# Second layer-norm apply moved from the Vector engine to the Scalar engine, with the start-up order of loads, first-tile work and PE warm-up rearranged

A Trainium2 kernel in raw Bass, reviewed for correctness before it was run.

## The reference

~~~python
import numpy as np
import jax
import jax.numpy as jnp
def _softmax(x, axis=-1):
    return jax.nn.softmax(x, axis=axis)
def _gelu(x):
    return jax.nn.gelu(x, approximate=True)
def _silu(x):
    return jax.nn.silu(x)
def _sigmoid(x):
    return jax.nn.sigmoid(x)
def _layernorm(x, axis=-1, eps=1e-05):
    m = jnp.mean(x, axis=axis, keepdims=True)
    v = jnp.var(x, axis=axis, keepdims=True)
    return (x - m) / jnp.sqrt(v + eps)
def _scatter_add(tgt, idx, src, axis=0):
    return tgt.at[idx].add(src)
def _segment_sum(src, seg, n):
    return jax.ops.segment_sum(src, seg, n)
kernel_name = 'mk_xattn_ffn_d1_seqx_r4_6b7252'
def setup_inputs(seed: int=0):
    np.random.seed(seed)
    _w = jnp.asarray
    def _rec_inputs():
        import jax
        import jax.numpy as jnp
        _rk = jax.random.key(seed)
        x = -0.000125 + 0.9999 * jax.random.normal(jax.random.fold_in(_rk, 1), (2, 512, 1024), jnp.float32)
        _lenS = 512 - jax.random.randint(jax.random.fold_in(_rk, 7), (2,), 0, max(1, 512 // 4) + 1, jnp.int32)
        _lenS2 = 1024 - jax.random.randint(jax.random.fold_in(_rk, 8), (2,), 0, max(1, 1024 // 4) + 1, jnp.int32)
        _ctx_4096P = jax.random.normal(jax.random.fold_in(_rk, 11), (2, 16, 1024), jnp.float32)
        _ctx_4096c = jax.random.dirichlet(jax.random.fold_in(_rk, 511), 0.3 * jnp.ones((16,), jnp.float32), (2, 1024))
        _ctx_4096t = jnp.einsum('bsk,bkd->bsd', _ctx_4096c, _ctx_4096P)
        _ctx_4096t = _ctx_4096t * jax.lax.rsqrt(jnp.mean(jnp.square(_ctx_4096t)) + 1e-12) * 0.953939
        ctx_4096 = -5.72187e-05 + 0.999849 * (_ctx_4096t + 0.3 * jax.random.normal(jax.random.fold_in(_rk, 611), (2, 1024, 1024), jnp.float32))
        return (x, ctx_4096)
    x, ctx_4096 = _rec_inputs()
    def _L0_xattn_setup():
        import jax, jax.numpy as jnp
        import numpy as np
        QMIN = 0.0
        QMAX = 255.0
        def fake_quant(x, scale, zp):
            s = scale.reshape(())
            z = zp.reshape(())
            q = jnp.clip(jnp.round(x / s + z), QMIN, QMAX)
            return (q - z) * s
        key = jax.random.key(seed)
        k1, k2 = jax.random.split(key)
        B, M, K, N = (4, 512, 1024, 1024)
        x1 = jax.random.normal(k1, (B, M, K), dtype=jnp.float32)
        x2 = jax.random.normal(k2, (B, K, N), dtype=jnp.float32)
        x1_scale = jnp.full((1,), 8.0 / 255.0, dtype=jnp.float32)
        x1_zp = jnp.full((1,), 128.0, dtype=jnp.float32)
        x2_scale = jnp.full((1,), 8.0 / 255.0, dtype=jnp.float32)
        x2_zp = jnp.full((1,), 128.0, dtype=jnp.float32)
        return {'x1': x1, 'x2': x2, 'x1_scale': x1_scale, 'x1_zp': x1_zp, 'x2_scale': x2_scale, 'x2_zp': x2_zp}
    _L0_xattn_all = _L0_xattn_setup()
    _L0_xattn_in = {k: v for k, v in _L0_xattn_all.items() if k in ('x1_scale', 'x1_zp', 'x2_scale', 'x2_zp')}
    del _L0_xattn_all
    def _L0_ffn_setup():
        import jax, jax.numpy as jnp
        import numpy as np
        B, S, D_IN, D_OUT = (2, 512, 1024, 1024)
        E, K, R = (8, 2, 16)
        SCALING = 32.0 / 16.0
        key = jax.random.key(seed)
        ks = jax.random.split(key, 6)
        x = jax.random.normal(ks[0], (B, S, D_IN), dtype=jnp.float32)
        gate_w = jax.random.normal(ks[1], (E, D_IN), dtype=jnp.float32) * 0.02
        base_w = jax.random.normal(ks[2], (D_OUT, D_IN), dtype=jnp.float32) * 0.02
        base_b = jax.random.normal(ks[3], (D_OUT,), dtype=jnp.float32) * 0.02
        lora_A = jax.random.normal(ks[4], (E, R, D_IN), dtype=jnp.float32) * 0.02
        lora_B = jax.random.normal(ks[5], (E, D_OUT, R), dtype=jnp.float32) * 0.02
        return {'x': x, 'gate_w': gate_w, 'base_w': base_w, 'base_b': base_b, 'lora_A': lora_A, 'lora_B': lora_B}
    _L0_ffn_all = _L0_ffn_setup()
    _L0_ffn_in = {k: v for k, v in _L0_ffn_all.items() if k in ('gate_w', 'base_w', 'base_b', 'lora_A', 'lora_B')}
    del _L0_ffn_all
    return {'x': x, 'ctx_4096': ctx_4096, 'L0_xattn_x1_scale': _L0_xattn_in['x1_scale'], 'L0_xattn_x1_zp': _L0_xattn_in['x1_zp'], 'L0_xattn_x2_scale': _L0_xattn_in['x2_scale'], 'L0_xattn_x2_zp': _L0_xattn_in['x2_zp'], 'L0_ffn_gate_w': _L0_ffn_in['gate_w'], 'L0_ffn_base_w': _L0_ffn_in['base_w'], 'L0_ffn_base_b': _L0_ffn_in['base_b'], 'L0_ffn_lora_A': _L0_ffn_in['lora_A'], 'L0_ffn_lora_B': _L0_ffn_in['lora_B']}
def reference(x, ctx_4096, L0_xattn_x1_scale, L0_xattn_x1_zp, L0_xattn_x2_scale, L0_xattn_x2_zp, L0_ffn_gate_w, L0_ffn_base_w, L0_ffn_base_b, L0_ffn_lora_A, L0_ffn_lora_B):
    import jax
    import jax.numpy as jnp
    def _L0_xattn_ref(x1, x2, x1_scale, x1_zp, x2_scale, x2_zp):
        import jax, jax.numpy as jnp
        import numpy as np
        QMIN = 0.0
        QMAX = 255.0
        def fake_quant(x, scale, zp):
            s = scale.reshape(())
            z = zp.reshape(())
            q = jnp.clip(jnp.round(x / s + z), QMIN, QMAX)
            return (q - z) * s
        q1 = fake_quant(x1, x1_scale, x1_zp)
        q2 = fake_quant(x2, x2_scale, x2_zp)
        return jnp.matmul(q1, q2)
    def _L0_ffn_ref(x, gate_w, base_w, base_b, lora_A, lora_B):
        import jax, jax.numpy as jnp
        import numpy as np
        B, S, D_IN, D_OUT = (2, 512, 1024, 1024)
        E, K, R = (8, 2, 16)
        SCALING = 32.0 / 16.0
        gate_logits = jnp.einsum('bsd,ed->bse', x, gate_w)
        weights, selected = jax.lax.top_k(gate_logits, K)
        weights = jax.nn.softmax(weights.astype(jnp.float32), axis=2).astype(x.dtype)
        result = jnp.einsum('bsd,od->bso', x, base_w) + base_b
        w_full = jnp.sum(jax.nn.one_hot(selected, E, dtype=x.dtype) * weights[..., None], axis=2)
        low = jnp.einsum('bsd,erd->ebsr', x, lora_A)
        lora_out = jnp.einsum('ebsr,eor,bse->bso', low, lora_B, w_full)
        result = result + SCALING * lora_out
        return result
    x = x + _L0_xattn_ref(_layernorm(x, axis=-1), ctx_4096, L0_xattn_x1_scale, L0_xattn_x1_zp, L0_xattn_x2_scale, L0_xattn_x2_zp)
    x = x + _L0_ffn_ref(_layernorm(x, axis=-1), L0_ffn_gate_w, L0_ffn_base_w, L0_ffn_base_b, L0_ffn_lora_A, L0_ffn_lora_B)
    return x
_drawn_inputs = setup_inputs
def setup_inputs(seed=0):
    import zlib
    import numpy as np
    out = dict(_drawn_inputs(seed))
    spreads = {}
    factors = {'L0_ffn_gate_w': 8.0, 'L0_ffn_base_b': 64.0, 'L0_ffn_lora_A': 8.0, 'L0_ffn_lora_B': 8.0}
    for name, (base, spread) in spreads.items():
        noise = np.random.default_rng([zlib.crc32(name.encode()), seed]).standard_normal(out[name].shape)
        drawn = base * np.exp(spread * noise) if base else spread * noise
        out[name] = jnp.asarray(drawn.astype(out[name].dtype))
    for name, factor in factors.items():
        out[name] = (out[name] * factor).astype(out[name].dtype)
    return out
~~~

## The kernel before

This version passed the check below.

Parts that the change does not touch are left out, as marked.

~~~python
from contextlib import ExitStack
import concourse.bass as bass
from concourse import mybir
F32 = mybir.dt.float32
F32R = mybir.dt.float32r
F16 = mybir.dt.float16
I16 = mybir.dt.int16
U16 = mybir.dt.uint16
U32 = mybir.dt.uint32
ALU = mybir.AluOpType
ACT = mybir.ActivationFunctionType
P = 128
HALF = 512
CENTRE = 128.0
QMAX = 255.0
EPS = 1e-5
SCALING = 2.0
RING = 4
QSLOTS = 3
POOL_SCALED = (2, 5)
ACT_X = (1, 2, 3)
WARM_UP = 20
def xattn_ffn(nc, x, ctx, scales, w_t, ag_t, b_t, base_b, out):
    NB, S, D = x.shape
    S2 = ctx.shape[1]
    TILES = NB * S // P
    TPB = S // P
    KT = D // P
    CT = S2 // P
    AG = ag_t.shape[1] // KT
    ER = b_t.shape[0]
    E = AG - ER
    R = ER // E
    assert ER == P and D == 2 * HALF and CT == KT and TPB == RING and TILES == 2 * TPB
    x_d = x.rearrange("b (t p) d -> (b t) p d", p=P)
    out_d = out.rearrange("b (t p) d -> (b t) p d", p=P)
# ... lines 37 to 39 left out
    def sb(name, shape, dt, at=None):
        size = mybir.dt.size(dt)
        for n in shape[1:]:
            size *= n
        where = place[0] if at is None else at
        if at is None:
            place[0] += (size + 31) // 32 * 32
        return nc.alloc_sbuf_tensor_at(name, shape, dt, offset=where)
    with ExitStack() as stack:
        def psum(name, shape, dt=F32):
            return stack.enter_context(nc.psum_tensor(name, shape, dt))
        def sem(name):
            return stack.enter_context(nc.semaphore(name))
# ... lines 53 to 85 left out
        q_ss = sb("q_ss", [P, 4], F32)
        eps = sb("eps", [P, 1], F32)
        ln_v = sb("ln_v", [P, 2, TILES], F32)
        stats = sb("stats", [P, 2, TILES, 2, 6], F32)
        mv = sb("mv", [P, 2, TILES, 2], F32)
        r0 = sb("r0", [P, 2, TILES], F32)
        r_v = sb("r_v", [P, 2, TILES], F32)
        r_h = sb("r_h", [P, 2, TILES], F32)
        rstd = sb("rstd", [P, 2, TILES], F32)
        qa = sb("qa", [P, TILES], F32)
        qn = sb("qn", [P, TILES], F32)
        qb = sb("qb", [P, TILES], F32)
        rowsum = sb("rowsum", [P, TILES], F32)
        rowfix = sb("rowfix", [P, TILES], F32)
        low_g = sb("low_g", [P, AG], F32)
        top = sb("top", [P, 8], F32)
        top_i = sb("top_i", [P, 8], U32)
        ex = sb("ex", [P, 1], F32)
        den = sb("den", [P, 1], F32)
        w0 = sb("w0", [P, 1], F32)
        hot = sb("hot", [P, 2, E], F32)
        assert place[0] <= nc.sbuf_usable_end
        ps_even = [psum(f"ps_even{h}", [P, HALF]) for h in range(2)]
        ps_odd = [psum(f"ps_odd{h}", [P, HALF]) for h in range(2)]
        ps_att = [psum(f"ps_att{h}", [P, HALF]) for h in range(2)]
# ... lines 111 to 113 left out
        def att_bank(t):
            return ps_odd if t == 1 else ps_even if t == 2 else ps_att
        def y_bank(t, g):
            return ps_g if (t, g) == (0, 1) else ps_t
        ps_th = ps_t[:, :].bitcast(F16)
        low_t = ps_g[:, HALF - P:HALF]
        x0_rest = sem("x0_rest")
        x_in = [sem(f"x_in{t}") for t in range(TILES)]
        spare_in = [sem(f"spare_in{k}") for k in range(TPB)]
        ring_in = [sem(f"ring_in{r}") for r in range(RING)]
        w_in = [sem(f"w_in{k}") for k in range(KT)]
        ag_in = sem("ag_in")
        b_in = sem("b_in")
        q_loaded = sem("q_loaded")
        stored = sem("stored")
        consts = sem("consts")
        q_ready = sem("q_ready")
        ss_ready = sem("ss_ready")
        dve_step = sem("dve_step")
        pool_step = sem("pool_step")
        var_ready = [sem(f"var_ready{i}") for i in range(2)]
        logv_ready = [sem(f"logv_ready{i}") for i in range(2)]
        r0_ready = [sem(f"r0_ready{i}") for i in range(2)]
        qb_ready = sem("qb_ready")
        qx_ready = [sem(f"qx_ready{t}") for t in range(TILES)]
        c1_ready = sem("c1_ready")
        c1t_psum = sem("c1t_psum")
        c1t_in = {t: sem(f"c1t_in{t}") for t in range(TPB, TILES)}
        c1t_ready = sem("c1t_ready")
        rowsum_ready = sem("rowsum_ready")
        rowfix_ready = sem("rowfix_ready")
        cact_ready = sem("cact_ready")
        cpool_ready = sem("cpool_ready")
        c2_ready = sem("c2_ready")
        csum_ready = sem("csum_ready")
        colsum_psum = sem("colsum_psum")
        zfix_ready = sem("zfix_ready")
        zfix_added = {t: sem(f"zfix_added{t}") for t in range(2, TILES)}
        x1_first = sem("x1_first")
        att_done = sem("att_done")
        att_taken = sem("att_taken")
        y_ready = sem("y_ready")
        bias_added = [sem(f"bias_added{t}") for t in range(TILES)]
        yt_psum = sem("yt_psum")
        yhi_ready = sem("yhi_ready")
        ylo_ready = sem("ylo_ready")
# ... lines 160 to 177 left out
        def context_raw(k):
            return x_sb[:, TPB + k, :] if k < TPB else ring[:, k % RING, :]
        def context_landed(eng, k):
            if k < TPB:
                eng.wait_ge(spare_in[k], 16)
            else:
                eng.wait_ge(ring_in[k % RING], 16 * (k // RING))
        def context_scaled(eng, k):
            if k in POOL_SCALED:
                eng.wait_ge(cpool_ready, POOL_SCALED.index(k) + 1)
            else:
                eng.wait_ge(cact_ready, act_scaled.index(k) + 1)
        def rows_of(part, t, k):
# ... lines 191 to 193 left out
        def _(sp):
            def load_x(t):
                if t >= TPB:
                    context_scaled(sp, t - TPB)
                if t == 0:
                    for h in range(2):
                        cols = slice(h * HALF, (h + 1) * HALF)
                        sp.dma_start(x_sb[:, 0, cols], x_d[0][:, cols]).then_inc(x_in[0] if h == 0 else x0_rest, 16)
                    return
                if t == TPB:
                    for i in range(2, TPB):
                        sp.wait_ge(zfix_added[i], 16)
                if t == 1:
                    sp.wait_ge(consts, 4 + E)
                sp.dma_start(x_sb[:, t, :], x_d[t]).then_inc(x_in[t], 16)
            def load_context(k):
                if k == 1:
                    sp.wait_ge(consts, 4 + E)
                if k < TPB:
                    sp.dma_start(context_raw(k), ctx_d[k]).then_inc(spare_in[k], 16)
                    return
                if k >= 2 * RING:
                    context_scaled(sp, k - RING)
                sp.dma_start(context_raw(k), ctx_d[k]).then_inc(ring_in[k % RING], 16)
            def transpose_c1(t):
                sp.wait_ge(c1_ready, t + 1)
                sp.wait_ge(att_done, t - 3)
                sp.dma_start(c1t[:, t % 4], c1[:, t % 4, :], transpose=True).then_inc(c1t_in[t], 16)
            def load_ag():
                sp.dma_start(ag_raw[:, :], ag_t).then_inc(ag_in, 16)
            def load_w(k):
                sp.dma_start(w_raw[:, k, :], w_d[k]).then_inc(w_in[k], 16)
            def load_b():
                sp.dma_start(b_raw[:, :], b_t).then_inc(b_in, 16)
            def store(t, h):
                cols = slice(h * HALF, (h + 1) * HALF)
                sp.wait_ge(out_ready, 2 * t + h + 1)
                sp.dma_start(out_d[t][:, cols], x_sb[:, t, cols]).then_inc(stored, 16)
            load_x(0)
            for k in range(0, 2):
                load_x(k + 1)
                load_context(k)
            for k in range(2, 7):
                load_context(k)
            load_x(3)
            load_context(7)
            load_context(8)
            load_b()
            load_w(0)
            load_ag()
            for k in range(1, 8):
                load_w(k)
            load_x(4)
            for k in range(9, 15):
                load_context(k)
            for k in range(5, 8):
                load_x(k)
            load_context(15)
            store(0, 0)
            transpose_c1(4)
            transpose_c1(5)
            transpose_c1(6)
            transpose_c1(7)
            store(0, 1)
            store(1, 0)
# ... lines 259 to 270 left out
            store(7, 1)
            sp.wait_ge(stored, 32 * TILES)
        @block.gpsimd
        def _(pool):
            steps = [0]
            def chain(ins):
                steps[0] += 1
                ins.then_inc(pool_step, 1)
                pool.wait_ge(pool_step, steps[0])
            pool.memset(eps[:, :], EPS).then_inc(consts, 1)
            chain(pool.memset(ident_f[:, :], 0.0))
            pool.affine_select(out=ident_f[:, :], in_=ident_f[:, :], compare_op=ALU.not_equal, fill=1.0, base=0,
                               pattern=[[-1, P]], channel_multiplier=1).then_inc(consts, 1)
            pool.wait_ge(consts, 2)
            pool.tensor_copy(ident_h[:, :], ident_f[:, :]).then_inc(consts, 1)
            pool.memset(ones[:, :], 1.0).then_inc(consts, 1)
            for e in range(E):
                pool.memset(iota[:, e:e + 1], float(e)).then_inc(consts, 1)
            def scale_context(k):
                pool.wait_ge(q_ready, 1)
# ... lines 291 to 293 left out
                pool.tensor_scalar(qc[:, k % QSLOTS, :], context_raw(k), q_rec[:, 2:3], q_in[:, 3:4],
                                   ALU.mult, ALU.add).then_inc(cpool_ready, 1)
            def add_zfix(t):
                pool.wait_ge(zfix_ready, 2 * (t // TPB) + 2)
                pool.wait_ge(qx_ready[t], 1)
                pool.dma_start(x_sb[:, t, :], zfix[:, :], accum_op=ALU.add).then_inc(zfix_added[t], 16)
            def add_bias(t):
                pool.wait_ge(y_ready, t + 1)
                if t == 0:
                    pool.wait_ge(w_in[KT - 1], 16)
# ... lines 304 to 316 left out
        def _(act):
            def first_guess(ln, t):
                act.wait_ge(var_ready[ln], t + 1)
                act.activation(ln_v[:, ln, t:t + 1], mv[:, ln, t, 1:2], ACT.Ln,
                               bias=eps[:, :]).then_inc(logv_ready[ln], 1)
                act.wait_ge(logv_ready[ln], t + 1)
                act.activation(r0[:, ln, t:t + 1], ln_v[:, ln, t:t + 1], ACT.Exp,
                               scale=-0.5).then_inc(r0_ready[ln], 1)
            def scale_context(k):
                act.wait_ge(q_ready, 1)
# ... lines 327 to 329 left out
                act.activation(qc[:, k % QSLOTS, :], context_raw(k), ACT.Relu, bias=q_in[:, 3:4],
                               scale=q_rec[:, 2:3]).then_inc(cact_ready, 1)
            def scale_x(t):
                act.wait_ge(qb_ready, t + 1)
                if t >= 2:
                    act.wait_ge(c1_ready, t - 1)
                act.activation(qx[:, t % 2, :], x_sb[:, t, :], ACT.Relu, bias=qb[:, t:t + 1],
                               scale=qa[:, t:t + 1]).then_inc(qx_ready[t], 1)
            def take_c1t(t):
                act.wait_ge(c1t_psum, t + 1)
                act.activation(c1t[:, t].rearrange("p k m -> p (k m)"), ps_th, ACT.Copy,
                               bias=-CENTRE if t == 0 else 0.0).then_inc(c1t_ready, 1)
            def zero_point_row(t):
                act.wait_ge(c1_ready, t + 1)
                act.activation(junk[:, :], c1[:, t % 4, :], ACT.Copy, bias=-CENTRE if t == 0 else 0.0,
                               accum_out=rowsum[:, t:t + 1]).then_inc(rowsum_ready, 1)
                if t == 0:
# ... lines 347 to 349 left out
            def zero_point_columns(b):
                act.wait_ge(colsum_psum, b + 1)
                if b == 0:
                    act.wait_ge(ss_ready, 1)
                else:
                    act.wait_ge(x1_first, 2)
                    for t in range(2, TPB):
                        act.wait_ge(zfix_added[t], 16)
                for h in range(2):
                    act.activation(zfix[:, h * HALF:(h + 1) * HALF], ps_even[h][:, :], ACT.Identity, bias=ssdd,
                                   scale=ssd1).then_inc(zfix_ready, 1)
            def split_w_hi(k):
                act.wait_ge(w_in[k], 16)
                act.activation(w_hi[:, k, :], w_raw[:, k, :], ACT.Copy).then_inc(whi_ready, 1)
            def split_b_hi():
                act.wait_ge(b_in, 16)
                act.activation(b_hi[:, :], b_raw[:, :], ACT.Copy).then_inc(bhi_ready, 1)
            def split_ag_hi():
                act.wait_ge(ag_in, 16)
                act.activation(ag[:, :, 0, :], ag_raw[:, :].rearrange("p (k n) -> p k n", k=KT),
                               ACT.Copy).then_inc(ag_hi_ready, 1)
            def split_y_hi(t, g):
                act.wait_ge(yt_psum, 2 * t + g + 1)
                if t >= 2:
                    act.wait_ge(ffn_done, t - 1)
                if t == 1:
                    act.wait_ge(ag_ready, 1)
                act.activation(yt[:, t % 2, 0, 4 * g:4 * g + 4, :].rearrange("p k m -> p (k m)"), y_bank(t, g)[:, :],
                               ACT.Copy).then_inc(yhi_ready, 1)
            def exp_gate(t):
                act.wait_ge(top_ready, t + 1)
                act.activation(ex[:, :], top[:, 0:1], ACT.Exp, bias=top[:, 1:2], scale=-1.0).then_inc(ex_ready, 1)
            def split_low_hi(t):
                act.wait_ge(lowt_psum, t + 1)
# ... lines 384 to 387 left out
            act.preload_act_table_set("natural_log_exp_and_others")
            act.wait_ge(consts, 1)
            first_guess(0, 0)
            first_guess(0, 1)
# ... lines 392 to 396 left out
            scale_context(3)
            scale_context(4)
            take_c1t(1)
            scale_context(6)
            scale_context(7)
            first_guess(0, 3)
            scale_x(2)
            zero_point_columns(0)
            scale_x(3)
            take_c1t(2)
            take_c1t(3)
            first_guess(1, 0)
            split_w_hi(0)
            split_ag_hi()
            split_b_hi()
            split_y_hi(0, 0)
            split_w_hi(1)
            split_y_hi(0, 1)
            split_w_hi(2)
            first_guess(1, 1)
            for k in range(3, 6):
                split_w_hi(k)
            split_y_hi(1, 0)
            split_w_hi(6)
            split_w_hi(7)
            split_y_hi(1, 1)
            first_guess(1, 2)
            scale_context(8)
            exp_gate(0)
            scale_context(9)
            zero_point_row(0)
            split_low_hi(0)
            exp_gate(1)
            zero_point_row(1)
            first_guess(0, 4)
            split_y_hi(2, 0)
            split_y_hi(2, 1)
            scale_context(10)
            scale_context(11)
            split_low_hi(1)
            scale_x(4)
            scale_context(12)
            scale_context(13)
            first_guess(1, 3)
            exp_gate(2)
            scale_context(14)
            scale_context(15)
            zero_point_row(2)
            split_y_hi(3, 0)
            split_low_hi(2)
            zero_point_row(3)
            zero_point_columns(1)
            first_guess(0, 5)
            first_guess(0, 6)
            first_guess(0, 7)
            split_y_hi(3, 1)
            scale_x(5)
            exp_gate(3)
            split_low_hi(3)
            first_guess(1, 4)
            scale_x(7)
            split_y_hi(4, 0)
            scale_x(6)
            split_y_hi(4, 1)
            first_guess(1, 5)
            zero_point_row(4)
            zero_point_row(5)
            split_y_hi(5, 0)
            exp_gate(4)
            split_low_hi(4)
            split_y_hi(5, 1)
            first_guess(1, 6)
            split_y_hi(6, 0)
            zero_point_row(6)
            split_y_hi(6, 1)
            exp_gate(5)
            split_low_hi(5)
            first_guess(1, 7)
            exp_gate(6)
            split_y_hi(7, 0)
            split_low_hi(6)
            split_y_hi(7, 1)
            exp_gate(7)
            split_low_hi(7)
            zero_point_row(7)
        @block.vector
        def _(dve):
            steps = [0]
            def chain(ins):
                steps[0] += 1
                ins.then_inc(dve_step, 1)
                dve.wait_ge(dve_step, steps[0])
            def quant_reciprocals():
                dve.wait_ge(q_loaded, 16)
                chain(dve.reciprocal(q_rec[:, :], q_in[:, :]))
                dve.tensor_scalar(q_d[:, :], q_in[:, :], -1.0, CENTRE, ALU.mult, ALU.add).then_inc(q_ready, 1)
            def quant_constants():
                dve.wait_ge(q_ready, 1)
                chain(dve.tensor_scalar(ss, q_in[:, 0:1], q_in[:, 2:3], None, ALU.mult))
                chain(dve.tensor_scalar(ssd1, ss, q_d[:, 1:2], None, ALU.mult))
                chain(dve.tensor_scalar(ssd2, ss, q_d[:, 3:4], None, ALU.mult))
                dve.tensor_scalar(ssdd, ssd1, q_d[:, 3:4], float(S2), ALU.mult, ALU.mult).then_inc(ss_ready, 1)
            def variance(ln, t):
                if ln == 0:
                    dve.wait_ge(x_in[t], 16)
                elif t < 2:
                    dve.wait_ge(x1_first, t + 1)
                else:
                    dve.wait_ge(att_taken, 2 * t + 2)
                dve.bn_stats(stats[:, ln, t, 0, :], x_sb[:, t, 0:HALF]).then_inc(dve_step, 1)
                steps[0] += 1
                if ln == 0 and t == 0:
                    dve.wait_ge(x0_rest, 16)
                chain(dve.bn_stats(stats[:, ln, t, 1, :], x_sb[:, t, HALF:D]))
                dve.bn_aggr(mv[:, ln, t, :], stats[:, ln, t, :, :].rearrange("p a b -> p (a b)")).then_inc(var_ready[ln], 1)
            def sharpen(ln, t):
                g = r0[:, ln, t:t + 1]
                dve.wait_ge(r0_ready[ln], t + 1)
                chain(dve.tensor_scalar(r_v[:, ln, t:t + 1], mv[:, ln, t, 1:2], EPS, g, ALU.add, ALU.mult))
                chain(dve.tensor_scalar(r_h[:, ln, t:t + 1], r_v[:, ln, t:t + 1], g, -0.5, ALU.mult, ALU.mult))
                chain(dve.tensor_scalar(rstd[:, ln, t:t + 1], r_h[:, ln, t:t + 1], 1.5, g, ALU.add, ALU.mult))
            def x_constants(t):
                sharpen(0, t)
                if t == 0:
                    dve.wait_ge(q_ready, 1)
                if t == 0:
                    chain(dve.tensor_scalar(qa[:, t:t + 1], rstd[:, 0, t:t + 1], q_rec[:, 0:1], None, ALU.mult))
                    dve.tensor_scalar(qb[:, t:t + 1], mv[:, 0, t, 0:1], qa[:, t:t + 1], q_in[:, 1:2],
                                      ALU.mult, ALU.subtract).then_inc(qb_ready, 1)
                    return
                chain(dve.tensor_scalar(qn[:, t:t + 1], rstd[:, 0, t:t + 1], q_rec[:, 0:1], -1.0, ALU.mult, ALU.mult))
                dve.tensor_scalar(qa[:, t:t + 1], rstd[:, 0, t:t + 1], q_rec[:, 0:1], None,
                                  ALU.mult).then_inc(dve_step, 1)
                steps[0] += 1
                dve.tensor_scalar(qb[:, t:t + 1], mv[:, 0, t, 0:1], qn[:, t:t + 1], q_in[:, 1:2],
                                  ALU.mult, ALU.add).then_inc(qb_ready, 1)
            def scale_first_x():
                dve.wait_ge(qb_ready, 1)
                dve.wait_ge(dve_step, steps[0])
                dve.tensor_scalar(qx[:, 0, :], x_sb[:, 0, :], qa[:, 0:1], qb[:, 0:1],
                                  ALU.mult, ALU.subtract).then_inc(qx_ready[0], 1)
            def cut_x(t):
                dve.wait_ge(qx_ready[t], 1)
                if t >= 4:
                    dve.wait_ge(c1t_psum, t - 3)
                    dve.wait_ge(rowsum_ready, t - 3)
                if t == 0:
# ... lines 544 to 554 left out
            def add_attention(t):
                dve.wait_ge(att_done, t + 1)
                if t == 0:
                    dve.wait_ge(ss_ready, 1)
                elif t > 1:
                    dve.wait_ge(zfix_added[t], 16)
                for h in range(2):
                    cols = slice(h * HALF, (h + 1) * HALF)
                    dve.scalar_tensor_tensor(out=x_sb[:, t, cols], in0=att_bank(t)[h][:, :], scalar=ss,
                                             in1=x_sb[:, t, cols], op0=ALU.mult, op1=ALU.add).then_inc(att_taken, 1)
            def add_zfix(t):
                dve.wait_ge(zfix_ready, 2)
                dve.wait_ge(att_taken, 2 * t + 2)
                dve.tensor_tensor(x_sb[:, t, :], x_sb[:, t, :], zfix[:, :], ALU.add).then_inc(x1_first, 1)
            def sum_context(k):
                a = c2[:, 0, :] if k == 1 else csum[:, :]
                if k > 1:
                    dve.wait_ge(csum_ready, k - 1)
                dve.wait_ge(c2_ready, CT + k + 1)
                dve.tensor_tensor(csum[:, :], a, c2[:, k, :], ALU.add).then_inc(csum_ready, 1)
            def normalise_x1(t):
                sharpen(1, t)
                if t >= 1:
                    dve.wait_ge(yt_psum, 2 * t)
                dve.tensor_scalar(y[:, :], x_sb[:, t, :], mv[:, 1, t, 0:1], rstd[:, 1, t:t + 1],
                                  ALU.subtract, ALU.mult).then_inc(y_ready, 1)
            def split_y_lo(t, g):
                dve.wait_ge(yhi_ready, 2 * t + g + 1)
                ks = slice(4 * g, 4 * g + 4)
                dve.tensor_tensor(yt[:, t % 2, 1, ks, :].rearrange("p k m -> p (k m)"), y_bank(t, g)[:, :],
                                  yt[:, t % 2, 0, ks, :].rearrange("p k m -> p (k m)").bitcast(F32),
                                  ALU.subtract).then_inc(ylo_ready, 1)
            def split_w_lo(k):
                dve.wait_ge(whi_ready, k + 1)
                dve.tensor_tensor(w_lo[:, k, :], w_raw[:, k, :], w_hi[:, k, :].bitcast(F32),
                                  ALU.subtract).then_inc(wlo_ready, 1)
            def split_b_lo():
                dve.wait_ge(bhi_ready, 1)
                dve.tensor_tensor(b_lo[:, :], b_raw[:, :], b_hi[:, :].bitcast(F32),
                                  ALU.subtract).then_inc(blo_ready, 1)
            def split_ag_lo():
                dve.wait_ge(ag_hi_ready, 1)
                dve.tensor_tensor(ag[:, :, 1, :], ag_raw[:, :].rearrange("p (k n) -> p k n", k=KT),
                                  ag[:, :, 0, :].bitcast(F32), ALU.subtract).then_inc(ag_ready, 1)
            def top_logits(t):
                dve.wait_ge(ag_done, t + 1)
# ... lines 601 to 605 left out
            def weigh_low(t):
                dve.wait_ge(top_ready, t + 1)
                chain(dve.max_index(top_i[:, :], top[:, :], low_g[:, ER:AG]))
                dve.wait_ge(ex_ready, t + 1)
                chain(dve.tensor_scalar(den[:, :], ex[:, :], 1.0, 1.0 / SCALING, ALU.add, ALU.mult))
                dve.reciprocal(w0[:, :], den[:, :]).then_inc(dve_step, 1)
                steps[0] += 1
                chain(dve.scalar_tensor_tensor(out=hot[:, 0, :], in0=iota[:, :], scalar=top_i[:, 1:2],
                                               in1=ex[:, :].broadcast_to([P, E]), op0=ALU.is_equal, op1=ALU.mult))
                chain(dve.scalar_tensor_tensor(out=hot[:, 1, :], in0=iota[:, :], scalar=top_i[:, 0:1],
                                               in1=hot[:, 0, :], op0=ALU.is_equal, op1=ALU.add))
                if t >= 1:
                    dve.wait_ge(lowt_psum, t)
                dve.scalar_tensor_tensor(out=low_w[:, :].rearrange("p (e r) -> p e r", e=E),
                                         in0=low_g[:, 0:ER].rearrange("p (e r) -> p e r", e=E), scalar=w0[:, :],
                                         in1=hot[:, 1, :].unsqueeze(2).broadcast_to([P, E, R]),
                                         op0=ALU.mult, op1=ALU.mult).then_inc(loww_ready, 1)
            def split_low_lo(t):
                dve.wait_ge(lthi_ready, t + 1)
                dve.tensor_tensor(lt_lo[:, :], low_t, lt_hi[:, :].bitcast(F32), ALU.subtract).then_inc(ltlo_ready, 1)
            def finish_tile(t):
                dve.wait_ge(bias_added[t], 16)
                dve.wait_ge(rowfix_ready, t + 1)
                for h in range(2):
                    dve.wait_ge(ffn_done if h else ffn_half, t + 1)
                    cols = slice(h * HALF, (h + 1) * HALF)
                    dve.scalar_tensor_tensor(out=x_sb[:, t, cols], in0=ffn_bank[t % 2][h][:, :],
                                             scalar=rowfix[:, t:t + 1], in1=x_sb[:, t, cols],
                                             op0=ALU.add, op1=ALU.add).then_inc(out_ready, 1)
            quant_reciprocals()
            variance(0, 0)
            quant_constants()
            x_constants(0)
            variance(0, 1)
            scale_first_x()
            cut_x(0)
            variance(0, 2)
            cut_context(0)
            x_constants(1)
            cut_context(1)
            cut_x(1)
            cut_context(2)
            x_constants(2)
            for k in range(3, 6):
                cut_context(k)
            variance(0, 3)
            cut_context(6)
            cut_context(7)
            x_constants(3)
            cut_x(2)
            add_attention(0)
            add_zfix(0)
            cut_x(3)
            variance(1, 0)
            add_attention(1)
            normalise_x1(0)
            add_zfix(1)
            variance(1, 1)
            split_y_lo(0, 0)
            split_ag_lo()
            split_y_lo(0, 1)
            normalise_x1(1)
            split_w_lo(0)
            split_b_lo()
            split_w_lo(1)
            add_attention(2)
            split_y_lo(1, 0)
            variance(1, 2)
            top_logits(0)
            split_w_lo(2)
            split_w_lo(3)
            split_y_lo(1, 1)
            normalise_x1(2)
            weigh_low(0)
            top_logits(1)
            for k in range(4, 8):
                split_w_lo(k)
            split_low_lo(0)
            weigh_low(1)
            variance(0, 4)
            finish_tile(0)
            split_y_lo(2, 0)
            x_constants(4)
            cut_context(8)
            cut_context(9)
# ... lines 691 to 694 left out
            split_low_lo(1)
            add_attention(3)
            variance(1, 3)
            cut_context(11)
            sum_context(3)
            cut_x(4)
            cut_context(12)
            top_logits(2)
            sum_context(4)
            weigh_low(2)
            cut_context(13)
            cut_context(14)
            normalise_x1(3)
            cut_context(15)
            finish_tile(1)
            sum_context(5)
            sum_context(6)
            split_y_lo(3, 0)
            sum_context(7)
            split_low_lo(2)
            variance(0, 5)
            variance(0, 6)
            variance(0, 7)
            x_constants(5)
            x_constants(6)
            split_y_lo(3, 1)
            top_logits(3)
            cut_x(5)
            weigh_low(3)
            add_attention(4)
            variance(1, 4)
            x_constants(7)
            normalise_x1(4)
            finish_tile(2)
            split_y_lo(4, 0)
            split_low_lo(3)
            add_attention(5)
            cut_x(6)
            split_y_lo(4, 1)
            variance(1, 5)
            cut_x(7)
            finish_tile(3)
            normalise_x1(5)
            top_logits(4)
            weigh_low(4)
            split_y_lo(5, 0)
            split_y_lo(5, 1)
            split_low_lo(4)
            add_attention(6)
            variance(1, 6)
            normalise_x1(6)
            split_y_lo(6, 0)
            split_y_lo(6, 1)
            finish_tile(4)
            top_logits(5)
            weigh_low(5)
            add_attention(7)
            split_low_lo(5)
            variance(1, 7)
            normalise_x1(7)
            top_logits(6)
            weigh_low(6)
            finish_tile(5)
            split_y_lo(7, 0)
            split_low_lo(6)
            split_y_lo(7, 1)
            top_logits(7)
            weigh_low(7)
            split_low_lo(7)
            finish_tile(6)
            finish_tile(7)
        @block.tensor
        def _(pe):
            t_bank_free = [None]
            def wait_t_bank():
                if t_bank_free[0] is not None:
                    pe.wait_ge(*t_bank_free[0])
            def warm_up():
                for _i in range(WARM_UP):
                    pe.matmul(ps_g[:, :], ones[:, :], ones[:, :].unsqueeze(1).broadcast_to([P, HALF // P, P]),
                              start=True, stop=True)
            def keep_warm(n):
                for _i in range(n):
                    pe.matmul(ps_g[:, :], ones[:, :], ones[:, :].unsqueeze(1).broadcast_to([P, HALF // P, P]),
                              start=True, stop=True)
            def transpose_c1(t):
                wait_t_bank()
                pe.wait_ge(c1_ready, t + 1)
                for k in range(KT):
                    ins = pe.transpose(ps_th[:, k * P:(k + 1) * P], c1[:, t % 4, k * P:(k + 1) * P], ident_h[:, :])
                ins.then_inc(c1t_psum, 1)
                t_bank_free[0] = (c1t_ready, t + 1)
            def transpose_y(t, g):
                if y_bank(t, g) is ps_t:
                    wait_t_bank()
                pe.wait_ge(y_ready, t + 1)
                for k in range(4 * g, 4 * g + 4):
                    ins = pe.transpose(y_bank(t, g)[:, (k % 4) * P:(k % 4 + 1) * P], y[:, k * P:(k + 1) * P], ident_f[:, :])
                ins.then_inc(yt_psum, 1)
                if y_bank(t, g) is ps_t:
                    t_bank_free[0] = (ylo_ready, 2 * t + g + 1)
            def attention(t, k):
                pe.wait_ge(c2_ready, CT * (t // TPB) + k + 1)
                if k == 0:
                    if t < TPB:
                        pe.wait_ge(c1t_ready, t + 1)
                    else:
                        pe.wait_ge(c1t_in[t], 16)
                    if t == 2:
# ... lines 804 to 878 left out
            def transpose_low(t):
                pe.wait_ge(loww_ready, t + 1)
                if t == 0:
                    pe.wait_ge(top_ready, 2)
                else:
                    pe.wait_ge(ltlo_ready, t)
                pe.transpose(low_t, low_w[:, :], ident_f[:, :]).then_inc(lowt_psum, 1)
            def lora(t, h):
                if h == 0:
                    pe.wait_ge(ltlo_ready, t + 1)
                    if t == 0:
                        pe.wait_ge(blo_ready, 1)
                cols = slice(h * HALF, (h + 1) * HALF)
                bank = ffn_bank[t % 2][h][:, :]
                pe.matmul(bank, lt_hi[:, :], b_hi[:, cols], start=False, stop=False)
                pe.matmul(bank, lt_hi[:, :], b_lo[:, cols], start=False, stop=False)
                ins = pe.matmul(bank, lt_lo[:, :], b_hi[:, cols], start=False, stop=True)
                ins.then_inc(ffn_done if h else ffn_half, 1)
            pe.wait_ge(consts, 4)
            warm_up()
            keep_warm(14)
            transpose_c1(0)
            keep_warm(10)
            column_sums_first(0)
            column_sums_first(1)
            attention(0, 0)
            transpose_c1(1)
            attention(0, 1)
            attention(0, 2)
            for k in range(2, 6):
                column_sums_first(k)
            for k in range(3, 6):
                attention(0, k)
            attention(1, 0)
            column_sums_first(6)
# ... lines 914 to 1064 left out
_SCALES = ("L0_xattn_x1_scale", "L0_xattn_x1_zp", "L0_xattn_x2_scale", "L0_xattn_x2_zp")
def kernel(**inputs):
# ... lines 1067 to 1084 left out
    aps = {name: nc.dram_tensor(name, a.shape, _mybir.dt.from_np(a.dtype), kind="ExternalInput").ap()
           for name, a in laid.items()}
    out = nc.dram_tensor("out_x", x.shape, _mybir.dt.float32, kind="ExternalOutput").ap()
# ... lines 1088 to 1092 left out
~~~

## The change

The change takes the full-width normalisation of x1 off the busy Vector engine. DVE now computes the per-row constant `nmr = -mean * rstd` in `y_constants`, and ScalarE produces `y` with one Identity activation, `scale=rstd` and `bias=nmr`, handed over through the new semaphore `norm_ready`. The start is also tightened: the first x tile runs straight through statistics, scale and cut in `first_tile`. Context and weight loads are reordered so that early tiles arrive first, and the warm-up matmuls are paced by real progress semaphores.

~~~diff
--- before.py
+++ after.py
@@ -18,9 +18,9 @@
 RING = 4
 QSLOTS = 3
 POOL_SCALED = (2, 5)
 ACT_X = (1, 2, 3)
-WARM_UP = 20
+WARM_UP = 14
 def xattn_ffn(nc, x, ctx, scales, w_t, ag_t, b_t, base_b, out):
     NB, S, D = x.shape
     S2 = ctx.shape[1]
     TILES = NB * S // P
@@ -94,8 +94,9 @@
         rstd = sb("rstd", [P, 2, TILES], F32)
         qa = sb("qa", [P, TILES], F32)
         qn = sb("qn", [P, TILES], F32)
         qb = sb("qb", [P, TILES], F32)
+        nmr = sb("nmr", [P, TILES], F32)
         rowsum = sb("rowsum", [P, TILES], F32)
         rowfix = sb("rowfix", [P, TILES], F32)
         low_g = sb("low_g", [P, AG], F32)
         top = sb("top", [P, 8], F32)
@@ -134,8 +135,9 @@
         var_ready = [sem(f"var_ready{i}") for i in range(2)]
         logv_ready = [sem(f"logv_ready{i}") for i in range(2)]
         r0_ready = [sem(f"r0_ready{i}") for i in range(2)]
         qb_ready = sem("qb_ready")
+        norm_ready = sem("norm_ready")
         qx_ready = [sem(f"qx_ready{t}") for t in range(TILES)]
         c1_ready = sem("c1_ready")
         c1t_psum = sem("c1t_psum")
         c1t_in = {t: sem(f"c1t_in{t}") for t in range(TPB, TILES)}
@@ -202,14 +204,16 @@
                     return
                 if t == TPB:
                     for i in range(2, TPB):
                         sp.wait_ge(zfix_added[i], 16)
-                if t == 1:
-                    sp.wait_ge(consts, 4 + E)
+                if t == 2:
+                    sp.wait_ge(x0_rest, 16)
                 sp.dma_start(x_sb[:, t, :], x_d[t]).then_inc(x_in[t], 16)
             def load_context(k):
-                if k == 1:
+                if k == 0:
                     sp.wait_ge(consts, 4 + E)
+                elif k == 1:
+                    sp.wait_ge(x0_rest, 16)
                 if k < TPB:
                     sp.dma_start(context_raw(k), ctx_d[k]).then_inc(spare_in[k], 16)
                     return
                 if k >= 2 * RING:
@@ -229,21 +233,25 @@
                 cols = slice(h * HALF, (h + 1) * HALF)
                 sp.wait_ge(out_ready, 2 * t + h + 1)
                 sp.dma_start(out_d[t][:, cols], x_sb[:, t, cols]).then_inc(stored, 16)
             load_x(0)
-            for k in range(0, 2):
-                load_x(k + 1)
-                load_context(k)
-            for k in range(2, 7):
-                load_context(k)
+            load_context(0)
+            load_x(1)
+            load_context(1)
+            load_context(2)
+            load_context(3)
+            load_x(2)
+            load_context(4)
+            load_context(5)
             load_x(3)
+            load_context(6)
             load_context(7)
-            load_context(8)
-            load_b()
             load_w(0)
             load_ag()
             for k in range(1, 8):
                 load_w(k)
+            load_b()
+            load_context(8)
             load_x(4)
             for k in range(9, 15):
                 load_context(k)
             for k in range(5, 8):
@@ -367,8 +375,14 @@
             def split_ag_hi():
                 act.wait_ge(ag_in, 16)
                 act.activation(ag[:, :, 0, :], ag_raw[:, :].rearrange("p (k n) -> p k n", k=KT),
                                ACT.Copy).then_inc(ag_hi_ready, 1)
+            def normalise_x1(t):
+                act.wait_ge(norm_ready, t + 1)
+                if t >= 1:
+                    act.wait_ge(yt_psum, 2 * t)
+                act.activation(y[:, :], x_sb[:, t, :], ACT.Identity, bias=nmr[:, t:t + 1],
+                               scale=rstd[:, 1, t:t + 1]).then_inc(y_ready, 1)
             def split_y_hi(t, g):
                 act.wait_ge(yt_psum, 2 * t + g + 1)
                 if t >= 2:
                     act.wait_ge(ffn_done, t - 1)
@@ -405,23 +419,26 @@
             scale_x(3)
             take_c1t(2)
             take_c1t(3)
             first_guess(1, 0)
+            normalise_x1(0)
             split_w_hi(0)
             split_ag_hi()
             split_b_hi()
             split_y_hi(0, 0)
             split_w_hi(1)
             split_y_hi(0, 1)
             split_w_hi(2)
             first_guess(1, 1)
+            normalise_x1(1)
             for k in range(3, 6):
                 split_w_hi(k)
             split_y_hi(1, 0)
             split_w_hi(6)
             split_w_hi(7)
             split_y_hi(1, 1)
             first_guess(1, 2)
+            normalise_x1(2)
             scale_context(8)
             exp_gate(0)
             scale_context(9)
             zero_point_row(0)
@@ -437,8 +454,9 @@
             scale_x(4)
             scale_context(12)
             scale_context(13)
             first_guess(1, 3)
+            normalise_x1(3)
             exp_gate(2)
             scale_context(14)
             scale_context(15)
             zero_point_row(2)
@@ -453,26 +471,30 @@
             scale_x(5)
             exp_gate(3)
             split_low_hi(3)
             first_guess(1, 4)
+            normalise_x1(4)
             scale_x(7)
             split_y_hi(4, 0)
             scale_x(6)
             split_y_hi(4, 1)
             first_guess(1, 5)
+            normalise_x1(5)
             zero_point_row(4)
             zero_point_row(5)
             split_y_hi(5, 0)
             exp_gate(4)
             split_low_hi(4)
             split_y_hi(5, 1)
             first_guess(1, 6)
+            normalise_x1(6)
             split_y_hi(6, 0)
             zero_point_row(6)
             split_y_hi(6, 1)
             exp_gate(5)
             split_low_hi(5)
             first_guess(1, 7)
+            normalise_x1(7)
             exp_gate(6)
             split_y_hi(7, 0)
             split_low_hi(6)
             split_y_hi(7, 1)
@@ -571,14 +593,12 @@
                 if k > 1:
                     dve.wait_ge(csum_ready, k - 1)
                 dve.wait_ge(c2_ready, CT + k + 1)
                 dve.tensor_tensor(csum[:, :], a, c2[:, k, :], ALU.add).then_inc(csum_ready, 1)
-            def normalise_x1(t):
+            def y_constants(t):
                 sharpen(1, t)
-                if t >= 1:
-                    dve.wait_ge(yt_psum, 2 * t)
-                dve.tensor_scalar(y[:, :], x_sb[:, t, :], mv[:, 1, t, 0:1], rstd[:, 1, t:t + 1],
-                                  ALU.subtract, ALU.mult).then_inc(y_ready, 1)
+                dve.tensor_scalar(nmr[:, t:t + 1], mv[:, 1, t, 0:1], rstd[:, 1, t:t + 1], -1.0,
+                                  ALU.mult, ALU.mult).then_inc(norm_ready, 1)
             def split_y_lo(t, g):
                 dve.wait_ge(yhi_ready, 2 * t + g + 1)
                 ks = slice(4 * g, 4 * g + 4)
                 dve.tensor_tensor(yt[:, t % 2, 1, ks, :].rearrange("p k m -> p (k m)"), y_bank(t, g)[:, :],
@@ -631,15 +651,17 @@
                     cols = slice(h * HALF, (h + 1) * HALF)
                     dve.scalar_tensor_tensor(out=x_sb[:, t, cols], in0=ffn_bank[t % 2][h][:, :],
                                              scalar=rowfix[:, t:t + 1], in1=x_sb[:, t, cols],
                                              op0=ALU.add, op1=ALU.add).then_inc(out_ready, 1)
-            quant_reciprocals()
-            variance(0, 0)
+            def first_tile():
+                variance(0, 0)
+                quant_reciprocals()
+                x_constants(0)
+                scale_first_x()
+                cut_x(0)
+            first_tile()
             quant_constants()
-            x_constants(0)
             variance(0, 1)
-            scale_first_x()
-            cut_x(0)
             variance(0, 2)
             cut_context(0)
             x_constants(1)
             cut_context(1)
@@ -657,15 +679,15 @@
             add_zfix(0)
             cut_x(3)
             variance(1, 0)
             add_attention(1)
-            normalise_x1(0)
+            y_constants(0)
             add_zfix(1)
             variance(1, 1)
             split_y_lo(0, 0)
             split_ag_lo()
             split_y_lo(0, 1)
-            normalise_x1(1)
+            y_constants(1)
             split_w_lo(0)
             split_b_lo()
             split_w_lo(1)
             add_attention(2)
@@ -674,9 +696,9 @@
             top_logits(0)
             split_w_lo(2)
             split_w_lo(3)
             split_y_lo(1, 1)
-            normalise_x1(2)
+            y_constants(2)
             weigh_low(0)
             top_logits(1)
             for k in range(4, 8):
                 split_w_lo(k)
@@ -703,9 +725,9 @@
             sum_context(4)
             weigh_low(2)
             cut_context(13)
             cut_context(14)
-            normalise_x1(3)
+            y_constants(3)
             cut_context(15)
             finish_tile(1)
             sum_context(5)
             sum_context(6)
@@ -723,9 +745,9 @@
             weigh_low(3)
             add_attention(4)
             variance(1, 4)
             x_constants(7)
-            normalise_x1(4)
+            y_constants(4)
             finish_tile(2)
             split_y_lo(4, 0)
             split_low_lo(3)
             add_attention(5)
@@ -733,26 +755,26 @@
             split_y_lo(4, 1)
             variance(1, 5)
             cut_x(7)
             finish_tile(3)
-            normalise_x1(5)
+            y_constants(5)
             top_logits(4)
             weigh_low(4)
             split_y_lo(5, 0)
             split_y_lo(5, 1)
             split_low_lo(4)
             add_attention(6)
             variance(1, 6)
-            normalise_x1(6)
+            y_constants(6)
             split_y_lo(6, 0)
             split_y_lo(6, 1)
             finish_tile(4)
             top_logits(5)
             weigh_low(5)
             add_attention(7)
             split_low_lo(5)
             variance(1, 7)
-            normalise_x1(7)
+            y_constants(7)
             top_logits(6)
             weigh_low(6)
             finish_tile(5)
             split_y_lo(7, 0)
@@ -773,9 +795,15 @@
                 for _i in range(WARM_UP):
                     pe.matmul(ps_g[:, :], ones[:, :], ones[:, :].unsqueeze(1).broadcast_to([P, HALF // P, P]),
                               start=True, stop=True)
             def keep_warm(n):
-                for _i in range(n):
+                if n == 0:
+                    pe.wait_ge(r0_ready[0], 1)
+                elif n == 1:
+                    pe.wait_ge(qb_ready, 1)
+                else:
+                    pe.wait_ge(c1t_psum, n - 1)
+                for _i in range(3):
                     pe.matmul(ps_g[:, :], ones[:, :], ones[:, :].unsqueeze(1).broadcast_to([P, HALF // P, P]),
                               start=True, stop=True)
             def transpose_c1(t):
                 wait_t_bank()
@@ -895,11 +923,12 @@
                 ins = pe.matmul(bank, lt_lo[:, :], b_hi[:, cols], start=False, stop=True)
                 ins.then_inc(ffn_done if h else ffn_half, 1)
             pe.wait_ge(consts, 4)
             warm_up()
-            keep_warm(14)
+            keep_warm(0)
+            keep_warm(1)
             transpose_c1(0)
-            keep_warm(10)
+            keep_warm(2)
             column_sums_first(0)
             column_sums_first(1)
             attention(0, 0)
             transpose_c1(1)
~~~

## The check

The check is the build for the chip, then a run in the instruction-level simulator with its race detector on. The run must end, and the outputs must be finite and agree with the reference within bounds. The ways it can end:

A. it passes
B. a data race: two accesses to the same memory (SBUF, PSUM or DRAM) that nothing orders, a PSUM bank conflict among them
C. a semaphore race: a wait that different increments can meet, or an increment or clear that is not ordered with a wait and can change what the wait sees
D. deadlock or hang: instructions wait on each other for ever, whether the build finds the cycle, the simulator stops, or the run times out
E. NaN or inf turns up in an output or on the way
F. wrong values: finite, but they differ from the reference by more than the check allows
G. a read of memory that was never written or still holds another tile's data, or an access out of bounds
H. the build refuses the kernel: no space, an operand or instruction that the hardware rules do not allow, or a check of the builder such as low-precision accumulation
I. the chip stops the program with an error

## The review, before the run

**Cross-engine order of the new handoff (highest risk).** ScalarE and DVE are in-order queues with blocking waits. Each `normalise_x1(t)` on ScalarE waits for `norm_ready >= t + 1`. That count comes only from the (t+1)-th `y_constants` on DVE. Everything DVE does before that call must therefore need nothing that ScalarE issues after its `normalise_x1(t)`.

- t=0: DVE needs att_done 2 and r0_ready[1] >= 1. `first_guess(1, 0)` and `scale_x(3)` come earlier on ScalarE. Safe.
- t=1: DVE first does `split_y_lo(0, 0)`, `split_ag_lo()` and `split_y_lo(0, 1)`. Their ScalarE halves come before `normalise_x1(1)`. Safe.
- t=2: DVE needs whi_ready 4, yhi_ready 4 and r0_ready[1] >= 3, all issued earlier. Safe.
- t=3: ScalarE runs `first_guess(1, 3)`, `normalise_x1(3)`, `exp_gate(2)`, `scale_context(14)`. DVE runs `top_logits(2)`, `sum_context(4)`, `weigh_low(2)`, `cut_context(13)`, `cut_context(14)`, `y_constants(3)`.
  - `weigh_low(2)` contains `dve.wait_ge(ex_ready, t + 1)`, so it needs ex_ready = 3. Only `exp_gate(0)` and `exp_gate(1)` precede this point on ScalarE, so ex_ready is 2.
  - The third increment is `exp_gate(2)`, queued behind `act.wait_ge(norm_ready, t + 1)` with value 4. norm_ready is then 3.
  - The fourth increment is `y_constants(3)`, queued behind `weigh_low(2)`. Each engine waits for the other for ever.
  - `cut_context(14)` would close a second cycle, since its input comes from `scale_context(14)`, also behind `normalise_x1(3)`.

The old code escaped because the normalise ran on DVE. ScalarE went from `first_guess(1, 3)` straight to `exp_gate(2)` without waiting for DVE's later work.

- t=4 to 7: the ScalarE inputs that DVE needs before each `y_constants` are issued before the matching `normalise_x1`. For t=4, `x_constants(7)` needs `first_guess(0, 7)`, which is earlier. No cycle shows there.

**Data order of y and x_sb.** `y` is rewritten only after `act.wait_ge(yt_psum, 2 * t)`, so both transposes of the previous tile have read it. x_sb is complete when read: DVE waited for x1_first or att_taken before its statistics, and norm_ready carries that order. The bias DMA into x_sb waits for `y_ready`, now raised by ScalarE after its read. `rstd` is chained before the `nmr` instruction. Safe.

**First tile.** `sharpen(0, 0)` reads `mv` only after r0_ready, which follows var_ready. `quant_reciprocals()` still precedes the use of `q_rec`, and ss_ready is still raised once. Safe.

**SP queue.** The consts wait of 4 + E moves to `load_context(0)`. x0_rest reaches 16 from a load already issued. Ring waits and counts per slot are unchanged. The weights no longer sit behind the wait in `load_context(8)`. That matters only if the omitted allocations overlay `w_raw` or `b_raw` on an early buffer, which is a small residual race risk.

**PE.** `keep_warm(0)` and `keep_warm(1)` wait for r0_ready[0] and qb_ready, neither of which needs PE. `keep_warm(2)` waits for c1t_psum >= 1, just raised by `transpose_c1(0)`. ps_g has no other use that early in the lines shown. Safe.

**Numerics and legality.** x*rstd - mean*rstd is the same normalisation up to fp32 rounding. The Trainium skill's "ScalarE: Activation LUTs" page gives scale and bias as a single fused multiply-add. Identity with pointer scale and bias already runs in `zero_point_columns`. `nmr` adds 32 bytes per partition.

Least trusted place: `normalise_x1(3)` ahead of `exp_gate(2)`, against `y_constants(3)` behind `weigh_low(2)`.

Chances: A 2%, B 3%, C 1%, D 91%, E 0.5%, F 1%, G 0.5%, H 0.5%, I 0.5%.
Forecast: D.

## The result

The version deadlocked.

~~~text
DeadlockException: Deadlock detected!
simulate(): machine quiescent with 17 timeline(s) still parked — deadlock:
  core 0 I-162: parked on SemWait { wait: SyncWait { sync_type: semaphore, id: 150, ant_name: Some("c1_ready"), wait_mode: sem_ge_imm, wait_value: Some(6), wait_reg: None }, receive_overhead_ns: 0 }
  core 0 I-1729: parked on DeviceAcquire { device: Engine { engine: PE, component: WAIT_STAGE }, role: OTHER, parts: DeviceParts { mask: 65535, mode: 0 } }
  core 0 I-1729: parked on SemWait { wait: SyncWait { sync_type: semaphore, id: 174, ant_name: Some("y_ready"), wait_mode: sem_ge_imm, wait_value: Some(4), wait_reg: None }, receive_overhead_ns: 29 }
  core 0 I-1730: parked on DeviceAcquire { device: Engine { engine: PE, component: WAIT_STAGE }, role: OTHER, parts: DeviceParts { mask: 65535, mode: 0 } }
  core 0 I-1731: parked on DeviceAcquire { device: Engine { engine: PE, component: WAIT_STAGE }, role: OTHER, parts: DeviceParts { mask: 65535, mode: 0 } }
  core 0 I-1732: parked on DeviceAcquire { device: Engine { engine: PE, component: WAIT_STAGE }, role: OTHER, parts: DeviceParts { mask: 65535, mode: 0 } }
  core 0 I-1734: parked on DeviceAcquire { device: Engine { engine: PE, component: WAIT_STAGE }, role: OTHER, parts: DeviceParts { mask: 65535, mode: 0 } }
  core 0 I-241: parked on SemWait { wait: SyncWait { sync_type: semaphore, id: 164, ant_name: Some("zfix_ready"), wait_mode: sem_ge_imm, wait_value: Some(4), wait_reg: None }, receive_overhead_ns: 8 }
  core 0 I-435: parked on SemWait { wait: SyncWait { sync_type: semaphore, id: 141, ant_name: Some("norm_ready"), wait_mode: sem_ge_imm, wait_value: Some(4), wait_reg: None }, receive_overhead_ns: 4 }
  core 0 I-897: parked on SemWait { wait: SyncWait { sync_type: semaphore, id: 194, ant_name: Some("ex_ready"), wait_mode: sem_ge_imm, wait_value: Some(3), wait_reg: None }, receive_overhead_ns: 7 }
  core 0 I-899: parked on DeviceAcquire { device: Engine { engine: DVE, component: WAIT_STAGE }, role: OTHER, parts: DeviceParts { mask: 65535, mode: 0 } }
  core 0 I-900: parked on DeviceAcquire { device: Engine { engine: DVE, component: WAIT_STAGE }, role: OTHER, parts: DeviceParts { mask: 65535, mode: 0 } }
  core 0 I-902: parked on DeviceAcquire { device: Engine { engine: DVE, component: WAIT_STAGE }, role: OTHER, parts: DeviceParts { mask: 65535, mode: 0 } }
  core 0 I-904: parked on DeviceAcquire { device: Engine { engine: DVE, component: WAIT_STAGE }, role: OTHER, parts: DeviceParts { mask: 65535, mode: 0 } }
  Core 0: ACT waits for DVE, DVE waits for ACT.
[cut]
~~~

## The repair

A later version passed the same check. Against the failing version:

~~~diff
--- before.py
+++ after.py
@@ -449,58 +449,58 @@
             split_y_hi(2, 0)
             split_y_hi(2, 1)
             scale_context(10)
             scale_context(11)
             split_low_hi(1)
             scale_x(4)
             scale_context(12)
             scale_context(13)
             first_guess(1, 3)
-            normalise_x1(3)
             exp_gate(2)
             scale_context(14)
             scale_context(15)
             zero_point_row(2)
+            normalise_x1(3)
             split_y_hi(3, 0)
             split_low_hi(2)
             zero_point_row(3)
             zero_point_columns(1)
             first_guess(0, 5)
             first_guess(0, 6)
             first_guess(0, 7)
             split_y_hi(3, 1)
             scale_x(5)
             exp_gate(3)
             split_low_hi(3)
             first_guess(1, 4)
+            scale_x(7)
             normalise_x1(4)
-            scale_x(7)
             split_y_hi(4, 0)
             scale_x(6)
             split_y_hi(4, 1)
             first_guess(1, 5)
-            normalise_x1(5)
             zero_point_row(4)
             zero_point_row(5)
+            normalise_x1(5)
             split_y_hi(5, 0)
             exp_gate(4)
             split_low_hi(4)
             split_y_hi(5, 1)
             first_guess(1, 6)
             normalise_x1(6)
             split_y_hi(6, 0)
             zero_point_row(6)
             split_y_hi(6, 1)
             exp_gate(5)
             split_low_hi(5)
             first_guess(1, 7)
+            exp_gate(6)
             normalise_x1(7)
-            exp_gate(6)
             split_y_hi(7, 0)
             split_low_hi(6)
             split_y_hi(7, 1)
             exp_gate(7)
             split_low_hi(7)
             zero_point_row(7)
         @block.vector
         def _(dve):
             steps = [0]
~~~

## Which parts matter

Each of these was run through the same check:

- the repair without its part at lines 475 to 476 (from `normalise_x1(4)`) of the failing version: passed the check
- the repair without its part at lines 481 to 484 (from `normalise_x1(5)`) of the failing version: passed the check
- the repair without its part at lines 496 to 497 (from `normalise_x1(7)`) of the failing version: passed the check
- only the part of the repair at lines 458 to 458 (from `normalise_x1(3)`) of the failing version: deadlocked, as before
- only the part of the repair at lines 463 to 463 (from `split_y_hi(3, 0)`) of the failing version: deadlocked, as before
- only the part of the repair at lines 475 to 476 (from `normalise_x1(4)`) of the failing version: deadlocked, as before

## Why

The fault is where `normalise_x1(3)` stands in the ScalarE program. It was placed ahead of work that the Vector engine needs before it can issue `y_constants(3)`.

Code order on ScalarE: `first_guess(1, 3)`, `normalise_x1(3)`, `exp_gate(2)`, `scale_context(14)`. Code order on DVE: `top_logits(2)`, `sum_context(4)`, `weigh_low(2)`, `cut_context(13)`, `cut_context(14)`, `y_constants(3)`.

1. ScalarE reaches `normalise_x1(3)` and its `act.wait_ge(norm_ready, t + 1)` asks for 4. DVE has issued `y_constants(0)` to `y_constants(2)`, one increment each, so the count is 3. This is I-435, parked on `norm_ready` 4.
2. DVE reaches `weigh_low(2)` and its `dve.wait_ge(ex_ready, t + 1)` asks for 3. Only `exp_gate(0)` and `exp_gate(1)` stand before the blocked ScalarE call, so the count is 2. This is I-897, parked on `ex_ready` 3.
3. The third `ex_ready` increment is `exp_gate(2)`, behind ScalarE's wait. The fourth `norm_ready` increment is `y_constants(3)`, behind DVE's wait. The tool says the same: "ACT waits for DVE, DVE waits for ACT."

The other semaphore waits in the list follow from this pair:

- `y_ready` 4 is `transpose_y` of tile 3, which needs `normalise_x1(3)` itself.
- `zfix_ready` 4 needs both increments of `zero_point_columns(1)`, later on ScalarE.
- `c1_ready` 6 is `transpose_c1(5)` on the SP queue. It needs `cut_x(5)`, which follows `weigh_low(2)` on DVE.

The PE and DVE entries on WAIT_STAGE read as instructions queued behind a parked one.

The earlier version had no such cycle. DVE did the normalisation, and ScalarE went from `first_guess(1, 3)` straight to `exp_gate(2)`.

The repair deletes `normalise_x1(3)` before `exp_gate(2)` and puts it back after `zero_point_row(2)`, before `split_y_hi(3, 0)`. `exp_gate(2)`, `scale_context(14)` and `scale_context(15)` now precede the wait, so DVE can get through to `y_constants(3)`. No semaphore or wait is weakened, so this is a cure and does not just quiet the check.

The two halves belong together, as the runs show:

- The deletion alone deadlocked. By reading, `split_y_hi(3, 0)` then waits for `yt_psum` 7, PE waits for `y_ready` 4, and nothing before that point on ScalarE supplies it. No tool text for that run is shown.
- The insertion alone leaves the original call in place, and it deadlocked.
- The move of `normalise_x1(4)` alone also leaves the call in place, and it deadlocked.

None of the moves of `normalise_x1(4)`, `normalise_x1(5)` and `normalise_x1(7)` is needed by itself, and reading finds no cycle that any of them breaks. The repair passed with each of them left out in turn. `normalise_x1(6)` was never moved. The changed loads, warm-up and first tile stayed as they were in the version that passed.

Not settled: the move of `normalise_x1(3)` without all three others was not run, though reading finds no further cycle. Moving it just past `exp_gate(2)` was not run either. It would probably leave a cycle, because `cut_context(14)` stands before `y_constants(3)` and takes its input from `scale_context(14)`. The body of `cut_context` is among the lines left out.

## On a chip

Yes, the kernel would hang on a chip: both waits are real semaphore waits on in-order engines, and nothing else in the code printed raises `norm_ready` to 4 or `ex_ready` to 3. This rests on the code and on the Trainium skill's "Debugging Trainium Hangs", which names an unsatisfiable set of semaphore waits as a cause of hangs; the failing version was not run on a chip.

## The review in hindsight

The review named the fault and chose its letter. The deciding step was to list, for each `normalise_x1(t)`, what DVE must finish before `y_constants(t)`, and to look for the ScalarE half of each item. At t=3 that gave "so ex_ready is 2" against a wait for 3, and `norm_ready` 3 against a wait for 4. The tool shows both of those waits among the parked ones.

Its finding for t=4 to 7, "No cycle shows there", also agrees with the runs. The repair passed with each of the moves for 4, 5 and 7 left out in turn, and the call for 6 was never moved.

The second cycle through `cut_context(14)` was inferred without the body of that helper. It fits the code, but no run tests it by itself.

The t=0 line is shorter than the real list: `add_zfix(0)` also needs `zfix_ready` 2, which `zero_point_columns(0)` supplies earlier on ScalarE. The conclusion there still holds.

## What to carry to other kernels

When work moves from one in-order engine to another, the receiving queue gains a new blocking wait at a fixed place. For every trip, list what the producing engine must finish before it raises that semaphore, and check that nothing on the list needs, directly or through a third engine, anything that the receiving engine issues after the wait. Hand-interleaved tiles need this trip by trip: here, by reading, seven of the eight calls closed no cycle and one did. The call also has to come before the first consumer in its own queue, so moving it means finding the window between the two limits.
